# A change to a kernel

A Trainium2 kernel in raw Bass. Each change is traced through the code before it is run; then its result is given, and at the end why.

## The inputs

The reference program's inputs, by name, type and shape:

~~~text
x: float32 [4, 512, 512]
fside_BxS2xS2_0: float32 [4, 512, 512]
ctx_1024: float32 [4, 512, 256]
L0_attn_w_qa: float32 [512, 384]
L0_attn_q_norm_w: float32 [384]
L0_attn_w_qb: float32 [384, 3072]
L0_attn_w_kva: float32 [512, 192]
L0_attn_kv_norm_w: float32 [128]
L0_attn_w_kvb: float32 [128, 4096]
L0_attn_w_o: float32 [2048, 512]
L0_ffn_router_w: float32 [8, 512]
L0_ffn_w1: float32 [8, 512, 128]
L0_ffn_w2: float32 [8, 128, 512]
L0_ffn_w3: float32 [8, 512, 128]
~~~

## The kernel

This version passes the check below. Parts that the changes do not touch are left out, as marked.

~~~python
import concourse.bass as bass
from concourse import mybir
from contextlib import ExitStack
import math
B, L, D = 4, 512, 512
P = 128
TB = L // P
NT = B * TB
DC = D // P
H, DN, DR, DV = 16, 128, 64, 128
QL, KVL = 384, 128
QC = QL // P
# ... lines 13 to 20 left out
def decoder_layer(nc, x, fside, ctxw, w_qa, q_norm_w, w_qb, w_kva, kv_norm_w, w_kvb, w_o,
# ... lines 22 to 28 left out
    def at(t, off, n):
        return t[:, off:off + n] if isinstance(off, int) else t[:, bass.ds(off, n)]
    x1_dram = nc.dram_tensor("x_after_attention", (B, L, D), fp32, kind="Internal").ap()
    with es:
# ... lines 33 to 36 left out
        scal = es.enter_context(nc.sbuf_tensor("scal", [P, 40], fp32))
        banks = [es.enter_context(nc.psum_tensor(f"bank{i}", [P, 512], fp32)) for i in range(8)]
        half = scal[:, 0:4]
# ... lines 40 to 53 left out
        arena = es.enter_context(nc.sbuf_tensor("arena", [P, ARENA], fp32))
# ... lines 55 to 151 left out
        def rows_of(par, first, n, rows, tile):
            v = at(arena16, place_of(par) + first, n).rearrange("p (a q) -> p a q", a=rows)
            return v[:, :, tile * P:(tile + 1) * P] if isinstance(tile, int) else v[:, :, bass.ds(tile * P, P)]
        def part_ct(par, tile):
            return rows_of(par, 0, CT_N, 2 * (QC + 1), tile)
        def part_cn(par, tile):
            return rows_of(par, CT_N, CN_N, 2, tile)
        def part_kr(par, tile):
            return rows_of(par, CT_N + CN_N, KR_N, 3, tile)
        def ct(par, hl, chunk, tok, n):
            return at(arena16, place_of(par) + ((hl * 4 + chunk) * L + tok), n)
        def cn(par, hl, tile):
            return at(arena16, place_of(par) + (CT_N + (hl * TB + tile) * P), P)
        def kr(par, kind, tok, n):
            return at(arena16, place_of(par) + (CT_N + CN_N + kind * L + tok), n)
        def wq(hl, chunk, head):
            return at(WQ, (hl * QC + chunk) * H * DN + head * DN, DN)
        def wr(hl, chunk, pair):
            return at(WR, (hl * QC + chunk) * H * DR + pair * 2 * DR, 2 * DR)
        def wo(hl, head):
            return at(WO, head * (2 * D) + hl * D, D)
        def ot(gpar, hl, head, tok, n):
            return at(OT, gpar * (2 * GH * L) + head * L + (hl * GH) * L + tok, n)
        def qn(h, hl, tok, n):
            return QN[:, (h * 2 + hl) * L + tok:(h * 2 + hl) * L + tok + n]
        def qr(par, kind, tok, n):
            return QR[:, (par * 3 + kind) * L + tok:(par * 3 + kind) * L + tok + n]
        def pt(hp, hl, kt, q, n):
            o = ((hp * 2 + hl) * TB + kt) * L + q
            return PT[:, o:o + n]
        def walk(eng, pair):
            def prep_of(d):
                n = d + TB
                return n, (n >> 2) & 1, n & 3
            for d in range(3):
                for j in range(2):
                    pair(2 * d + j, j, first=(d + j == 0), prep=prep_of(d))
            with eng.Fori(3, 12) as d:
                prep = prep_of(d)
                for j in range(2):
                    pair(d * 2 + j, j, prep=prep)
            with eng.Fori(12, 15) as d:
                for j in range(2):
                    pair(d * 2 + j, j)
            for j in range(2):
                pair(30 + j, j, last=(j == 1))
        PROJECT = {(0, 6): (4, range(0, 4)), (1, 0): (5, range(4, 6)), (1, 3): (5, range(6, 8)),
                   (1, 5): (4, range(0, 1)), (1, 6): (4, range(1, 5)), (0, 0): (5, range(5, 8))}
        ADD = {(1, 4): 5, (0, 1): 5}
        def started(q):
            return not (isinstance(q, int) and q < 0)
        XALL_AT = XA_AT - (B - 1) * TB * D
        XALL = arena[:, XALL_AT:XALL_AT + NT * D]
        place[0] = 0
        WF = [take(TB * D) for _ in range(2)]
        WC = [take(TB * INNER) for _ in range(2)]
        W1S = take(E * D)
        assert place[0] <= early_free
        W3S = take(E * D)
        W1B, W3B, W2B = (take(E * D, bf16) for _ in range(3))
        moe = place[0]
        NX = [take(TB * D) for _ in range(2)]
        HF = [take(TB * D) for _ in range(2)]
        WSB = [take(D) for _ in range(1)]
        assert place[0] <= XALL_AT
        place[0] = XALL_AT + NT * D
        ones = take(P)
        SG = [take(TB * INNER) for _ in range(2)]
        AG = [take(TB * INNER) for _ in range(2)]
        QX = [take(TB * D, bf16) for _ in range(2)]
        QXT = [take(DC * L, bf16) for _ in range(2)]
        QWT = [take(DC * L, bf16) for _ in range(2)]
        DIAG = [take(2 * D) for _ in range(2)]
        WSB.append(take(D))
        RWN = take(D)
        RT = take(DC * E)
        sm = [take(100) for _ in range(2)]
        AMT = [t[:, 0:32] for t in sm]
        AM = [t[:, 32:40] for t in sm]
        SS, RS = [t[:, 40:44] for t in sm], [t[:, 44:48] for t in sm]
# ... lines 232 to 237 stand in the diff
        XT32, XTB = take(D), take(D, bf16)
        MSG = take(E * FF)
        MH = take(E * FF, bf16)
        MHT = take(E * FF, bf16)
        ms = take(100)
        m6, mmv, mcar, meps, mrs = ms[:, 0:6], ms[:, 6:8], ms[:, 8:9], ms[:, 9:10], ms[:, 10:11]
        SCO, MX, IXF, IOTA, WV, WV2 = (ms[:, 16 + 8 * k:24 + 8 * k] for k in range(6))
        IX = ms[:, 64:72].bitcast(u32)
        DZ, EZ, DEN, P1, P2, mcar2 = (ms[:, 72 + k:73 + k] for k in range(6))
        (wf_in, wc_in, w1_in, w3_in, w2_in, rw_in, w_cast) = (
            sem(n) for n in ("wf_in", "wc_in", "w1_in", "w3_in", "w2_in", "rw_in", "w_cast"))
        x_in = [sem(f"x_in{b}") for b in range(B - 1)]
        late_const = sem("late_const")
        q_stat, q_agg, q_var, q_rstd, q_norm = (sem(n) for n in ("q_stat", "q_agg", "q_var", "q_rstd", "q_norm"))
        c_t, c_max, c_own, c_pow, c_diag, c_bc = (sem(n) for n in ("c_t", "c_max", "c_own", "c_pow", "c_diag", "c_bc"))
        x_q, x_t, x_te, w_q, w_t, w_te = (sem(n) for n in ("x_q", "x_t", "x_te", "w_q", "w_t", "w_te"))
        qx_r, qw_r, v_diag, v_bc, v_own, l_mm, l_out = (
            sem(n) for n in ("qx_r", "qw_r", "v_diag", "v_bc", "v_own", "l_mm", "l_out"))
        w_row, s_row, w_scaled, qx_c, qw_c, x_own, w_own = (
            sem(n) for n in ("w_row", "s_row", "w_scaled", "qx_c", "qw_c", "x_own", "w_own"))
        act_s, act_m, wsb_made, x2_made = sem("act_s"), sem("act_m"), sem("wsb_made"), sem("x2_made")
        rt_t, rt_made = sem("rt_t"), sem("rt_made")
        m_stat, m_agg, m_var, m_rstd, m_norm, m_t, m_t32, m_tb = (
            sem(n) for n in ("m_stat", "m_agg", "m_var", "m_rstd", "m_norm", "m_t", "m_t32", "m_tb"))
        m_sc, m_own, m_dz, m_ez, m_w = (sem(n) for n in ("m_sc", "m_own", "m_dz", "m_ez", "m_w"))
        m_x, m_silu, m_h, m_ht, m_hte, m_y, m_out, y_out = (
            sem(n) for n in ("m_x", "m_silu", "m_h", "m_ht", "m_hte", "m_y", "m_out", "y_out"))
        LIN = ((D, 0), (INNER, 1))
        def batch_of(r, u):
            return (r * 2 + (u + B - 1)) & (B - 1)
        def layer_of(r, l, u):
            return r * 4 + (l * 2 + u)
        def xall(n):
            return at(XALL, n * D, D)
        def later_sync(sp):
            def load_weights(u, l, b, after=None):
                w, s, done = ((fside, WF, wf_in), (ctxw, WC, wc_in))[l]
                if after is not None:
                    sp.wait_ge(w_q, after * TB + TB)
                    sp.wait_ge(done, 32)
                sp.dma_start(s[u].rearrange("p (t n) -> p t n", t=TB),
                             w[b].rearrange("(t p) n -> p t n", p=P)).then_inc(done, 16)
            sp.wait_ge(qn_mm, 2 * NPAIR)
            for l in range(2):
                for u in range(2):
                    load_weights(u, l, batch_of(0, u))
            for c in range(DC):
                sp.dma_start(W1S.rearrange("p (c e f) -> p c e f", c=DC, e=E)[:, c],
                             w1[:, c * P:(c + 1) * P, :].rearrange("e p f -> p e f")).then_inc(w1_in, 16)
            sp.wait_ge(y_added, NPAIR)
            for b in range(B - 1):
                sp.dma_start(at(XALL, b * TB * D, TB * D).rearrange("p (t n) -> p t n", t=TB),
                             x1_dram[b].rearrange("(t p) n -> p t n", p=P)).then_inc(x_in[b], 16)
            sp.dma_start(RWN[0:E, :], router_w).then_inc(rw_in, 16)
            for c in range(DC):
                sp.dma_start(W3S.rearrange("p (c e f) -> p c e f", c=DC, e=E)[:, c],
                             w3[:, c * P:(c + 1) * P, :].rearrange("e p f -> p e f")).then_inc(w3_in, 16)
            sp.wait_ge(w_cast, 1)
            sp.dma_start(W1S.rearrange("p (e n) -> p e n", e=E), w2.rearrange("e p n -> p e n")).then_inc(w2_in, 16)
            for l in range(2):
                for u in range(2):
                    load_weights(u, l, batch_of(1, u), layer_of(0, l, u))
            with sp.Fori(0, NT) as n:
                sp.wait_ge(m_out, n + 1)
                sp.dma_start(out.rearrange("b l n -> (b l) n")[bass.ds(n * P, P), :], xall(n)).then_inc(y_out, 16)
            sp.wait_ge(y_out, 16 * NT)
        def later_pool(pool):
            pool.wait_ge(y_added, NPAIR)
            pool.memset(ones, 1.0).then_inc(late_const, 1)
            with pool.Fori(0, B // 2) as r:
                for u in range(2):
                    pool.wait_ge(q_var, r * 2 + u + 1)
                    pool.tensor_tensor(qrs, qeps, half, ALU.pow).then_inc(q_rstd, 1)
                for wid, l in LIN:
                    nc_ = wid // P
                    for u in range(2):
                        pool.wait_ge(c_max, layer_of(r, l, u) + 1)
                        pool.tensor_tensor(SS[u][:, 0:nc_], AM[u][:, 0:nc_], phalf[:, 0:nc_], ALU.pow).then_inc(c_pow, 1)
                    for u in range(2):
                        li = layer_of(r, l, u)
                        W = WF[u] if l == 0 else WC[u]
                        pool.wait_ge(s_row, li + 1)
                        for t in range(TB):
# ... lines 321 to 326 stand in the diff
                                pool.wait_ge(act_s, (r * 2 + u) * TB + t + 1)
                                pool.tensor_tensor(AG[u][:, t * INNER:(t + 1) * INNER],
                                                   SG[u][:, t * INNER:(t + 1) * INNER],
                                                   HF[u][:, t * D + INNER:(t + 1) * D], ALU.mult).then_inc(act_m, 1)
            pool.wait_ge(l_out, B * 2 * TB)
# ... lines 332 to 342 stand in the diff
            act.wait_ge(w1_in, DC * 16)
            act.activation(W1B, W1S, ACT.Copy).then_inc(w_cast, 1)
            act.wait_ge(w3_in, DC * 16)
            act.activation(W3B, W3S, ACT.Copy).then_inc(w_cast, 1)
            def quantised(r, l, u, kind):
                wid, li = LIN[l][0], layer_of(r, l, u)
                c = wid // P
                made, rounded, tr, te, dst = ((x_q, qx_r, x_t, x_te, QXT), (w_q, qw_r, w_t, w_te, QWT))[kind]
                stride = wid if kind == 0 else D
                rows = (NX[u] if l == 0 else AG[u]) if kind == 0 else HF[u]
                for t in range(TB):
                    act.wait_ge(made, li * TB + t + 1)
                    act.activation(QX[u][:, t * D:t * D + wid], rows[:, t * stride:t * stride + wid], ACT.Copy,
                                   bias=-ROUND).then_inc(rounded, 1)
                for t in range(TB):
                    act.wait_ge(tr, li * TB + t + 1)
                    act.activation(dst[u].rearrange("p (c q) -> p c q", c=DC)[:, 0:c, t * P:(t + 1) * P],
                                   bankb[4 * u + t % 2][:, 0:wid].rearrange("p (c q) -> p c q", c=c),
                                   ACT.Copy).then_inc(te, 1)
            def silu(r, u):
                for t in range(TB):
                    act.wait_ge(l_out, layer_of(r, 0, u) * TB + t + 1)
                    act.activation(SG[u][:, t * INNER:(t + 1) * INNER], HF[u][:, t * D:t * D + INNER], ACT.Silu)\
                        .then_inc(act_s, 1)
            with act.Fori(0, B // 2) as r:
                for l in range(2):
                    for u in range(2):
                        wid, li = LIN[l][0], layer_of(r, l, u)
                        act.wait_ge(v_bc, li * 2 + 2)
                        act.activation(WSB[u][:, 0:wid], banks[4 * u + 3][:, 0:wid], ACT.Copy).then_inc(s_row, 1)
                    for kind in range(2):
                        for u in range(2):
                            quantised(r, l, u, kind)
                    for u in range(2):
                        act.wait_ge(w_row, layer_of(r, l, u) + 1)
                        act.activation(WSB[u], banks[4 * u + 2][:, :], ACT.Copy).then_inc(wsb_made, 1)
                    if l == 0:
                        for u in range(2):
                            silu(r, u)
            act.wait_ge(w2_in, 16)
            act.activation(W2B, W1S, ACT.Copy).then_inc(w_cast, 1)
            def front(n):
                act.wait_ge(m_t, n + 1)
                act.activation(XTB, banks[0][:, :], ACT.Copy).then_inc(m_tb, 1)
                act.activation(XT32, banks[0][:, :], ACT.Copy).then_inc(m_t32, 1)
            def silus(n):
                act.wait_ge(m_x, n + 1)
                for k in range(2):
                    last = act.activation(MSG[:, k * 512:(k + 1) * 512], banks[2 + k][:, :], ACT.Silu)
                last.then_inc(m_silu, 1)
            def evac(n):
                act.wait_ge(m_ht, n + 1)
                act.activation(MHT, bankb[6], ACT.Copy).then_inc(m_hte, 1)
            front(0)
            silus(0)
            front(1)
            with act.Fori(1, NT - 1) as n:
                silus(n)
                evac(n - 1)
                front(n + 1)
            silus(NT - 1)
            evac(NT - 2)
            evac(NT - 1)
        def later_dve(dve):
            def chain(sem_, turn, per):
                k = [0]
                def link(ins):
                    k[0] += 1
                    assert k[0] <= per
                    ins.then_inc(sem_, 1)
                    dve.wait_ge(sem_, turn * per + k[0])
                return link
            def norm_batch(r, u):
                s = r * 2 + u
                X = at(XALL, batch_of(r, u) * TB * D, TB * D)
                for t in range(TB):
                    last = dve.bn_stats(q6[:, 6 * t:6 * t + 6], xall(batch_of(r, u) * TB + t))
                last.then_inc(q_stat, 1)
                dve.wait_ge(q_stat, s + 1)
                dve.memset(qcar, 0.0)
                for t in range(TB):
                    last = dve.bn_aggr(qmv[:, 2 * t:2 * t + 2], q6[:, 6 * t:6 * t + 6])
                last.then_inc(q_agg, 1)
                dve.wait_ge(q_agg, s + 1)
                dve.tensor_scalar(qeps, qmv.rearrange("p (t a) -> p t a", a=2)[:, :, 1], 1e-5, None, ALU.add)\
                    .then_inc(q_var, 1)
                dve.wait_ge(q_rstd, s + 1)
                for t in range(TB):
                    dve.tensor_scalar(NX[u][:, t * D:(t + 1) * D], xall(batch_of(r, u) * TB + t),
                                      qmv[:, 2 * t:2 * t + 1], qrs[:, t:t + 1], ALU.subtract, ALU.mult)\
                        .then_inc(q_norm, 1)
            def scales(r, l, u):
                wid, li = LIN[l][0], layer_of(r, l, u)
                c = wid // P
                link = chain(c_own, li, 5)
                am = AM[u]
                for t in range(2 * TB):
                    a = (TB + t if t < TB else t - TB) * 4
                    dve.wait_ge(c_t, li * 2 * TB + t + 1)
                    dve.tensor_reduce(AMT[u][:, a:a + c], banks[4 * u + t % 2][:, 0:wid].rearrange("p (c q) -> p c q", c=c),
                                      AX.X, ALU.max, apply_absolute_value=True).then_inc(c_bc, 1)
                dve.wait_ge(c_bc, li * 2 * TB + 2 * TB)
                for k in range(2):
                    last = dve.tensor_reduce(am[:, 4 * k:4 * k + c],
                                             AMT[u][:, 16 * k:16 * k + 16].rearrange("p (t c) -> p c t", c=4)[:, 0:c],
                                             AX.X, ALU.max)
                link(last)
                link(dve.tensor_scalar(am, am, 1e-6, None, ALU.max))
                link(dve.reciprocal(am[:, 4:4 + c], am[:, 4:4 + c]))
                dve.tensor_tensor(am[:, 0:c], am[:, 0:c], am[:, 4:4 + c], ALU.mult).then_inc(c_max, 1)
                dve.wait_ge(c_pow, li + 1)
                link(dve.tensor_scalar(SS[u][:, 0:c], SS[u][:, 0:c], 1e-6, None, ALU.max))
                link(dve.reciprocal(RS[u][:, 0:c], SS[u][:, 0:c]))
                for k, v in ((0, RS[u]), (1, SS[u])):
                    for q in range(c):
                        last = dve.tensor_scalar(DIAG[u][:, k * D + q * P:k * D + (q + 1) * P], identf[:, :],
                                                 v[:, q:q + 1], None, ALU.mult)
                last.then_inc(c_diag, 1)
            def quantise(r, l, u, kind):
                wid, li = LIN[l][0], layer_of(r, l, u)
                vlink = chain(*((x_own, w_own)[kind], li, (4, 3)[kind]))
                src = (NX[u] if l == 0 else AG[u]) if kind == 0 else (WF[u] if l == 0 else WC[u])
                dst, sc, made = ((src, XM[u], x_q), (HF[u], WM[u], w_q))[kind]
                m3 = src.rearrange("p (t n) -> p t n", t=TB)
                d3 = dst.rearrange("p (t n) -> p t n", t=TB)
                iv = IV[u]
                if kind == 0:
                    dve.wait_ge(v_bc, li * 2 + 1)
                    for t in range(TB):
                        last = dve.tensor_tensor(d3[:, t, 0:wid], m3[:, t, :], banks[4 * u + 2][:, 0:wid], ALU.mult)
                    vlink(last)
                else:
                    dve.wait_ge(w_scaled, li + 1)
                vlink(dve.tensor_reduce(sc, d3[:, :, 0:wid], AX.X, ALU.max, apply_absolute_value=True))
                vlink(dve.tensor_scalar(sc, sc, 1e-6, 1.0 / QMAX, ALU.max, ALU.mult))
                vlink(dve.reciprocal(iv, sc))
                for t in range(TB):
                    dve.tensor_scalar(d3[:, t, 0:wid], d3[:, t, 0:wid], iv[:, t:t + 1], ROUND,
                                      ALU.mult, ALU.add).then_inc(made, 1)
                if kind == 1:
                    for q in range(TB):
                        last = dve.tensor_scalar(DIAG[u][:, q * P:(q + 1) * P], identf[:, :], WM[u][:, q:q + 1],
                                                 None, ALU.mult)
                    last.then_inc(v_diag, 1)
            def clip(r, l, u, kind):
                wid, li = LIN[l][0], layer_of(r, l, u)
                rounded, done = ((qx_r, qx_c), (qw_r, qw_c))[kind]
                q = QX[u].rearrange("p (t n) -> p t n", t=TB)[:, :, 0:wid]
                dve.wait_ge(rounded, li * TB + TB)
                dve.tensor_scalar(q, q, QMAX, -QMAX, ALU.min, ALU.max).then_inc(done, 1)
            def outputs(r, l, u):
                li = layer_of(r, l, u)
                dve.wait_ge(wsb_made, li + 1)
                dve.wait_ge(qw_r, li * TB + TB)
                for t in range(TB):
                    dve.wait_ge(l_mm, li * TB + t + 1)
# ... lines 499 to 505 stand in the diff
            dve.wait_ge(late_const, 1)
            with dve.Fori(0, B // 2) as r:
                for u in range(2):
                    if u == 1:
                        for b in range(B - 1):
                            dve.wait_ge(x_in[b], 16)
                    norm_batch(r, u)
                for l in range(2):
                    for u in range(2):
                        scales(r, l, u)
                    quantise(r, l, 0, 0)
                    quantise(r, l, 1, 0)
                    clip(r, l, 0, 0)
                    quantise(r, l, 0, 1)
                    clip(r, l, 1, 0)
                    quantise(r, l, 1, 1)
                    clip(r, l, 0, 1)
                    clip(r, l, 1, 1)
# ... lines 524 to 540 stand in the diff
                link(dve.tensor_copy(SCO, banks[1][:, 0:E]))
                dve.memset(mcar2, 0.0)
                link(dve.max(MX, SCO))
                dve.tensor_tensor(DZ, MX[:, 1:2], MX[:, 0:1], ALU.subtract).then_inc(m_dz, 1)
                link(dve.max_index(IX, MX, SCO))
                link(dve.tensor_copy(IXF, IX))
                dve.wait_ge(m_ez, n + 1)
                link(dve.tensor_scalar(DEN, EZ, 1.0, None, ALU.add))
                link(dve.reciprocal(P1, DEN))
                link(dve.tensor_tensor(P2, P1, EZ, ALU.mult))
                dve.tensor_scalar(WV, IOTA, IXF[:, 0:1], P1, ALU.is_equal, ALU.mult)
                dve.tensor_scalar(WV2, IOTA, IXF[:, 1:2], P2, ALU.is_equal, ALU.mult).then_inc(m_w, 1)
                dve.wait_ge(m_w, 2 * n + 1)
                dve.tensor_tensor(WV, WV, WV2, ALU.add).then_inc(m_w, 1)
            def gate(n):
                dve.wait_ge(m_silu, n + 1)
                dve.wait_ge(m_w, 2 * n + 2)
                if not (isinstance(n, int) and n == 0):
                    dve.wait_ge(m_ht, n)
                for e in range(E):
                    o = (e % 4) * FF
                    last = dve.scalar_tensor_tensor(out=MH[:, e * FF:(e + 1) * FF],
                                                    in0=banks[4 + e // 4][:, o:o + FF], scalar=WV[:, e:e + 1],
                                                    in1=MSG[:, e * FF:(e + 1) * FF], op0=ALU.mult, op1=ALU.mult)
                last.then_inc(m_h, 1)
            def add_out(n):
                dve.wait_ge(m_y, n + 1)
                dve.tensor_tensor(xall(n), banks[7][:, :], xall(n), ALU.add).then_inc(m_out, 1)
            dve.wait_ge(late_const, 2)
            dve.wait_ge(rt_t, 1)
            dve.tensor_copy(RT, banks[7][:, 0:DC * E]).then_inc(rt_made, 1)
            norm(0)
# ... lines 573 to 584 stand in the diff
        def later_pe(pe):
            def channels(r, l, u):
                wid, li = LIN[l][0], layer_of(r, l, u)
                W, src = (WF[u], NX[u]) if l == 0 else (WC[u], AG[u])
                pe.wait_ge(wf_in if l == 0 else wc_in, 32 * r + 32)
                if l == 1:
                    pe.wait_ge(l_out, (li - 1) * TB)
                for t in range(2 * TB):
                    if t >= TB:
                        pe.wait_ge(q_norm if l == 0 else act_m, (r * 2 + u) * TB + t - TB + 1)
                    if t >= 2:
                        pe.wait_ge(c_bc, li * 2 * TB + t - 1)
                    for q in range(wid // P):
                        a = (W if t < TB else src)[:, (t % TB) * wid + q * P:(t % TB) * wid + (q + 1) * P]
                        last = pe.transpose(banks[4 * u + t % 2][:, q * P:(q + 1) * P], a, identf[:, :])
                    last.then_inc(c_t, 1)
            def spread(r, l, u):
                wid, li = LIN[l][0], layer_of(r, l, u)
                pe.wait_ge(c_diag, li + 1)
                for k in range(2):
                    pe.matmul(banks[4 * u + 2 + k][:, 0:wid], ones, DIAG[u][:, k * D:k * D + wid],
                              start=True, stop=True).then_inc(v_bc, 1)
            def quantised_t(r, l, u, kind):
                wid, li = LIN[l][0], layer_of(r, l, u)
                clipped, done, te = ((qx_c, x_t, x_te), (qw_c, w_t, w_te))[kind]
                for t in range(TB):
                    if t == 0:
                        pe.wait_ge(clipped, li + 1)
                    if t >= 2:
                        pe.wait_ge(te, li * TB + t - 1)
                    elif kind == 1:
                        pe.wait_ge(x_te, li * TB + TB)
                    for q in range(wid // P):
                        last = pe.transpose(bankb[4 * u + t % 2][:, q * P:(q + 1) * P],
                                            QX[u][:, t * D + q * P:t * D + (q + 1) * P], identb[:, :])
                    last.then_inc(done, 1)
            def layer(r, l, u):
                c, li = LIN[l][0] // P, layer_of(r, l, u)
                pe.wait_ge(v_diag, li + 1)
                pe.matmul(banks[4 * u + 2][:, :], ones, DIAG[u][:, 0:D], start=True, stop=True).then_inc(w_row, 1)
                pe.wait_ge(w_te, li * TB + TB)
                for t in range(TB):
                    if t >= 2:
                        pe.wait_ge(l_out, li * TB + t - 1)
                    for q in range(c):
                        last = pe.matmul(banks[4 * u + t % 2][:, :], QXT[u][:, q * L + t * P:q * L + (t + 1) * P],
                                         QWT[u][:, q * L:(q + 1) * L], start=(q == 0), stop=(q == c - 1))
                    last.then_inc(l_mm, 1)
            pe.wait_ge(late_const, 1)
            with pe.Fori(0, B // 2) as r:
                for l in range(2):
                    for u in range(2):
                        channels(r, l, u)
                    for u in range(2):
                        spread(r, l, u)
                    for kind in range(2):
                        for u in range(2):
                            quantised_t(r, l, u, kind)
                    for u in range(2):
                        layer(r, l, u)
            pe.wait_ge(rw_in, 16)
            pe.wait_ge(x2_made, B)
            for q in range(DC):
                last = pe.transpose(banks[7][:, q * E:(q + 1) * E], RWN[0:E, q * P:(q + 1) * P], identf[0:E, 0:E])
            last.then_inc(rt_t, 1)
            pe.wait_ge(rt_made, 1)
            pe.wait_ge(w_cast, 3)
            def front(n):
                pe.wait_ge(m_norm, n + 1)
                if not (isinstance(n, int) and n == 0):
                    pe.wait_ge(m_t32, n)
                for q in range(DC):
                    last = pe.transpose(banks[0][:, q * P:(q + 1) * P], MXT[:, q * P:(q + 1) * P], identf[:, :])
# ... lines 658 to 663 stand in the diff
                last.then_inc(m_sc, 1)
            def up(n):
                pe.wait_ge(m_tb, n + 1)
                if not (isinstance(n, int) and n == 0):
                    pe.wait_ge(m_h, n)
                for w, bank in ((W1B, 2), (W3B, 4)):
                    for k in range(2):
                        for q in range(DC):
                            o = q * E * FF + k * 512
                            last = pe.matmul(banks[bank + k][:, :], XTB[:, q * P:(q + 1) * P], w[:, o:o + 512],
                                             start=(q == 0), stop=(q == DC - 1))
                last.then_inc(m_x, 1)
            def hidden_t(n):
                pe.wait_ge(m_h, n + 1)
                for e in range(E):
                    last = pe.transpose(bankb[6][:, e * FF:(e + 1) * FF], MH[:, e * FF:(e + 1) * FF], identb[:, :])
                last.then_inc(m_ht, 1)
            def down(n):
                pe.wait_ge(m_hte, n + 1)
                if not (isinstance(n, int) and n == 0):
                    pe.wait_ge(m_out, n)
                for e in range(E):
                    last = pe.matmul(banks[7][:, :], MHT[:, e * FF:(e + 1) * FF], W2B[:, e * D:(e + 1) * D],
                                     start=(e == 0), stop=(e == E - 1))
                last.then_inc(m_y, 1)
            front(0)
            router(0)
            up(0)
            front(1)
            router(1)
            with pe.Fori(1, NT - 1) as n:
                up(n)
                hidden_t(n - 1)
                front(n + 1)
                down(n - 1)
                router(n + 1)
            up(NT - 1)
            hidden_t(NT - 2)
            down(NT - 2)
            hidden_t(NT - 1)
            down(NT - 1)
        block = es.enter_context(nc.Block())
        @block.sync
        def _(sp):
            def load_xa(b):
                src = x[b] if isinstance(b, int) else x[bass.ds(b, 1)].rearrange("a l n -> (a l) n")
                sp.dma_start(XA.rearrange("p (t n) -> p t n", t=TB),
                             src.rearrange("(t p) n -> p t n", p=P)).then_inc(xa_in, 16)
            sp.dma_start(SA.rearrange("p (c n) -> p c n", c=DC)[:, :, 0:QL],
                         w_qa.rearrange("(c p) n -> p c n", p=P)).then_inc(wa_in, 16)
            sp.dma_start(SA.rearrange("p (c n) -> p c n", c=DC)[:, :, QL:AW],
                         w_kva.rearrange("(c p) n -> p c n", p=P)).then_inc(wa_in, 16)
            load_xa(0)
            sp.dma_start(qnw, q_norm_w.rearrange("(c p) -> p c", p=P), allow_slow_non_contiguous=True).then_inc(nw_in, 16)
            sp.dma_start(knw, kv_norm_w.rearrange("(c p) -> p c", p=P), allow_slow_non_contiguous=True).then_inc(nw_in, 16)
            sp.dma_start(SK, w_kvb).then_inc(wk_in, 16)
            sp.dma_start(ROPE, rope_tab).then_inc(tab_in, 16)
            sp.dma_start(SB.rearrange("p (c n) -> p c n", c=QC),
                         w_qb.rearrange("(c p) n -> p c n", p=P)).then_inc(wb_in, 16)
            sp.dma_start(SO.rearrange("p (h n) -> p h n", h=H),
                         w_o.rearrange("(h p) n -> p h n", p=P)).then_inc(wo_in, 16)
            def load_xt(n):
                if not (isinstance(n, int) and n == TB):
                    sp.wait_ge(xn_made, n)
                xf = x.rearrange("b l n -> (b l) n")
                src = xf[n * P:(n + 1) * P, :] if isinstance(n, int) else xf[bass.ds(n * P, P), :]
                sp.dma_start(XT, src).then_inc(xt_in, 16)
            def store_xa(b):
                sp.wait_ge(y_added, 8 * b + 8)
                dst = x1_dram[b] if isinstance(b, int) else x1_dram[bass.ds(b, 1)].rearrange("a l n -> (a l) n")
                sp.dma_start(dst.rearrange("(t p) n -> p t n", p=P),
                             XA.rearrange("p (t n) -> p t n", t=TB)).then_inc(xa_out, 16)
                sp.wait_ge(xa_out, 16 * b + 16)
            for d in range(4):
                load_xt(TB + d)
            with sp.Fori(1, 3) as b:
                load_xt(4 * b + 4)
                load_xt(4 * b + 5)
                load_xt(4 * b + 6)
                store_xa(b - 1)
# ... lines 744 to 749 left out
        def _(pool):
            pool.memset(half, -0.5).then_inc(const_made, 1)
# ... lines 752 to 763 left out
            def prep_rstd(n):
                pool.wait_ge(ln_var, n + 1)
                pool.tensor_tensor(rstd, veps, half[:, 0:1], ALU.pow).then_inc(ln_rstd, 1)
            def prep_norm(n):
                pool.wait_ge(sv_made, n + 1)
                pool.tensor_tensor(srq, sv, half[:, 0:2], ALU.pow).then_inc(srq_pow, 1)
# ... lines 770 to 773 left out
            def rope_sum(i):
                pool.wait_ge(r_rot, i + 1)
                pool.tensor_tensor(RT1, RT1, RT2, ALU.add).then_inc(r_sum, 1)
# ... lines 777 to 809 left out
        def _(act):
            act.preload_act_table_set("exp_and_others")
            def split_head(h, hp):
# ... lines 813 to 822 left out
                for kv in range(2):
                    last = act.activation(HK[:, hp * 512 + kv * 256:hp * 512 + kv * 256 + P],
                                          at(SK, h * 256 + kv * P, P), ACT.Copy, scale=ainv[:, 1 + kv:2 + kv])
                last.then_inc(hw_hi, 1)
            def split_out(h, hp):
                if not (isinstance(h, int) and h < 2):
                    act.wait_ge(hw_o, h - 1)
                act.activation(HO[:, hp * 1024:hp * 1024 + D], at(SO, h * D, D), ACT.Copy,
# ... lines 831 to 841 left out
            def all_heads():
# ... lines 843 to 848 left out
                with act.Fori(0, H // 2 - 1) as hh:
# ... lines 850 to 854 left out
                with act.Fori(H // 2 - 1, H // 2) as hh:
# ... lines 856 to 974 left out
        def _(dve):
# ... lines 976 to 1000 left out
            def split_head(h, hp):
# ... lines 1002 to 1013 left out
                for kv in range(2):
                    o = hp * 512 + kv * 256
                    last = dve.scalar_tensor_tensor(out=HK[:, o + P:o + 2 * P], in0=at(SK, h * 256 + kv * P, P),
# ... lines 1017 to 1019 left out
            def split_out(h, hp):
                dve.wait_ge(ho_hi, h + 1)
                o = hp * 1024
                dve.scalar_tensor_tensor(out=HO[:, o + D:o + 2 * D], in0=at(SO, h * D, D), scalar=ainv[:, 4:5],
# ... lines 1024 to 1035 left out
            def all_heads():
# ... lines 1037 to 1042 left out
                with dve.Fori(0, H // 2 - 1) as hh:
# ... lines 1044 to 1048 left out
                with dve.Fori(H // 2 - 1, H // 2) as hh:
# ... lines 1050 to 1052 left out
            def prep_ln(n):
# ... lines 1054 to 1064 left out
                dve.tensor_scalar(veps, mv[:, 1:2], 1e-5, None, ALU.add).then_inc(ln_var, 1)
# ... lines 1066 to 1072 left out
            def prep_var(n):
                dve.wait_ge(sq_done, n + 1)
                dve.tensor_scalar(sv[:, 0:1], ssq[:, 0:1], ua2[:, 0:1], 1e-6, ALU.mult, ALU.add)
                dve.tensor_scalar(sv[:, 1:2], ssq[:, 1:2], ua2[:, 1:2], 1e-6, ALU.mult, ALU.add).then_inc(sv_made, 1)
# ... lines 1077 to 1079 left out
            def prep_rope(n, tile):
                ps = banks[Y_BANK]
                dve.wait_ge(sq_done, n + 1)
                cos = at(ROPE, tile * 2 * DR, DR)
                sin0 = at(ROPE, (TB + tile) * 2 * DR, DR // 2)
                sin1 = at(ROPE, (TB + tile) * 2 * DR + DR // 2, DR // 2)
# ... lines 1086 to 1090 left out
            def prep_rope_sum(n):
                dve.wait_ge(kr_own, 4 * n + 1)
                dve.tensor_tensor(KF[:, 0:DR], KF[:, 0:DR], KF[:, DR:2 * DR], ALU.add).then_inc(kr_own, 1)
# ... lines 1094 to 1116 left out
            def row_max(G, g):
                n = ((g & 3) + 1) * P
                dve.wait_ge(s_mm, G + 1)
                dve.tensor_reduce(NEGM[:, g % 2:g % 2 + 1], banks[S_BANKS[g % 2]][:, 0:n], AX.X, ALU.max,
# ... lines 1121 to 1161 left out
            def add_y(q):
                dve.wait_ge(y_mm, q + 1)
                dve.wait_ge(xa_in, 16 * (q >> 3) + 16)
                xa = at(XA, (q & 3) * D, D)
                dve.scalar_tensor_tensor(out=xa, in0=banks[Y_BANK][:, :], scalar=sc_y, in1=xa, op0=ALU.mult,
                                         op1=ALU.add).then_inc(y_added, 1)
# ... lines 1168 to 1210 left out
            def largest(dst, src):
                return dve.tensor_reduce(dst, src, AX.X, ALU.max, apply_absolute_value=True)
# ... lines 1213 to 1241 left out
            dve.tensor_reduce(amax[:, 3:4], amaxq, AX.X, ALU.max)
# ... lines 1243 to 1257 left out
        def _(pe):
# ... lines 1259 to 1289 left out
            def all_heads():
# ... lines 1291 to 1294 left out
                with pe.Fori(1, H // 2 - 1) as hh:
# ... lines 1296 to 1298 left out
                with pe.Fori(H // 2 - 1, H // 2) as hh:
# ... lines 1300 to 1523 left out
~~~

## The check

Each version is built for the chip and then run in the instruction-level simulator with its race detector on. The run must end, and the outputs must be finite and agree with the reference within bounds. A version can fail by a data race, a semaphore race, a deadlock, NaN or inf, wrong values, a read of memory that it has not written, or a refusal by the build. The simulator fills memory that was never written with NaN and refuses most reads of bytes that still belong to an earlier tile.

## Change 1, to the kernel above

~~~diff
--- before.py
+++ after.py
@@ -232,6 +232,7 @@
         XM, WM = [t[:, 48:52] for t in sm], [t[:, 52:56] for t in sm]
         IV = [t[:, 56:60] for t in sm]
         q6, qmv, qcar = sm[0][:, 60:84], sm[1][:, 60:68], sm[1][:, 68:69]
+        pcar = sm[0][:, 84:85]
         qeps, qrs = sm[1][:, 70:74], sm[1][:, 74:78]
         place[0] = moe
         MXT = take(D)
@@ -321,6 +322,11 @@
                             last = pool.tensor_tensor(HF[u][:, t * D:t * D + wid], W[:, t * wid:(t + 1) * wid],
                                                       WSB[u][:, 0:wid], ALU.mult)
                         last.then_inc(w_scaled, 1)
+                    if l == 1:
+                        pool.wait_ge(l_out, layer_of(r, 1, 0) * TB + TB)
+                        pool.tensor_tensor(pcar, half[:, 0:1], half[:, 0:1], ALU.mult)
+                        X = at(XALL, batch_of(r, 0) * TB * D, TB * D)
+                        pool.tensor_tensor(X, X, HF[0], ALU.add).then_inc(x2_made, 1)
                     if l == 0:
                         for u in range(2):
                             for t in range(TB):
@@ -332,11 +338,21 @@
             for e in range(E):
                 last = pool.memset(IOTA[:, e:e + 1], float(e))
             last.then_inc(late_const, 1)
-            with pool.Fori(0, NT) as n:
+            def rstd_of(n):
                 pool.wait_ge(m_var, n + 1)
                 pool.tensor_tensor(mrs, meps, half[:, 0:1], ALU.pow).then_inc(m_rstd, 1)
+            def second(n):
                 pool.wait_ge(m_dz, n + 1)
                 pool.tensor_tensor(EZ, eone, DZ, ALU.pow).then_inc(m_ez, 1)
+            rstd_of(0)
+            second(0)
+            rstd_of(1)
+            rstd_of(2)
+            second(1)
+            with pool.Fori(1, NT - 2) as n:
+                rstd_of(n + 2)
+                second(n + 1)
+            second(NT - 1)
         def later_act(act):
             act.preload_act_table_set("silu_and_others")
             act.wait_ge(y_added, NPAIR)
@@ -499,7 +515,7 @@
                     dve.scalar_tensor_tensor(out=HF[u][:, t * D:(t + 1) * D], in0=banks[4 * u + t % 2][:, :],
                                              scalar=XM[u][:, t:t + 1], in1=WSB[u], op0=ALU.mult,
                                              op1=ALU.mult).then_inc(l_out, 1)
-                if l == 1:
+                if l == 1 and u == 1:
                     dve.wait_ge(l_out, li * TB + TB)
                     X = at(XALL, batch_of(r, u) * TB * D, TB * D)
                     dve.tensor_tensor(X, X, HF[u], ALU.add).then_inc(x2_made, 1)
@@ -524,17 +540,21 @@
                     for u in range(2):
                         outputs(r, l, u)
             dve.wait_ge(x2_made, B)
-            def norm(n):
+            def stats(n):
                 dve.bn_stats(m6, xall(n)).then_inc(m_stat, 1)
                 dve.wait_ge(m_stat, n + 1)
                 dve.memset(mcar, 0.0)
                 dve.bn_aggr(mmv, m6).then_inc(m_agg, 1)
                 dve.wait_ge(m_agg, n + 1)
                 dve.tensor_scalar(meps, mmv[:, 1:2], 1e-5, None, ALU.add).then_inc(m_var, 1)
+            def apply(n):
                 dve.wait_ge(m_rstd, n + 1)
                 if not (isinstance(n, int) and n == 0):
                     dve.wait_ge(m_t, n)
                 dve.tensor_scalar(MXT, xall(n), mmv[:, 0:1], mrs, ALU.subtract, ALU.mult).then_inc(m_norm, 1)
+            def norm(n):
+                stats(n)
+                apply(n)
             def route(n):
                 link = chain(m_own, n, 7)
                 dve.wait_ge(m_sc, n + 1)
@@ -573,12 +593,17 @@
             route(0)
             norm(1)
             gate(0)
+            norm(2)
             route(1)
-            with dve.Fori(1, NT - 1) as n:
-                norm(n + 1)
+            with dve.Fori(1, NT - 2) as n:
                 gate(n)
+                stats(n + 2)
                 add_out(n - 1)
+                apply(n + 2)
                 route(n + 1)
+            gate(NT - 2)
+            add_out(NT - 3)
+            route(NT - 1)
             gate(NT - 1)
             add_out(NT - 2)
             add_out(NT - 1)
@@ -658,6 +683,8 @@
                 last.then_inc(m_t, 1)
             def router(n):
                 pe.wait_ge(m_t32, n + 1)
+                if not (isinstance(n, int) and n == 0):
+                    pe.wait_ge(m_own, 7 * n - 6)
                 for q in range(DC):
                     last = pe.matmul(banks[1][:, 0:E], XT32[:, q * P:(q + 1) * P], RT[:, q * E:(q + 1) * E],
                                      start=(q == 0), stop=(q == DC - 1))
~~~

### Trace

1. The diff, in order.
 - `pcar = sm[0][:, 84:85]` is a new one-column name.
 - `later_pool`, layer loop: for `l == 1` there is a wait on `l_out`, a write of `pcar`, then an add of `HF[0]` into XALL batch `batch_of(r, 0)`, incrementing `x2_made`.
 - `later_pool`, MoE: the one loop over `m_var`/`m_dz` becomes `rstd_of` and `second`, skewed (`mrs`, `EZ`, `m_rstd`, `m_ez`).
 - `outputs`: the Vector add is now only for `u == 1`.
 - `norm` is split into `stats` and `apply` (`m6`, `mmv`, `meps`, `MXT`).
 - The DVE schedule: `norm(2)` is pulled into the prologue, the loop is `Fori(1, NT - 2)`, and an epilogue is added.
 - PE `router` gains `pe.wait_ge(m_own, 7 * n - 6)` (bank 1).

2. `pcar`. `sm[0]` has 100 columns. `q6` takes 60:84, `IV` takes 56:60, and `qmv`, `qcar`, `qeps` and `qrs` sit in `sm[1]`. Column 84 is free and nothing reads it. Its source `half[:, 0:1]` is memset by Pool at the start and already read by Pool. Closed.

3. Is the Pool add legal? `X` and `HF[0]` are both fp32 SBUF views of [128, 2048], with no PSUM operand. `at` makes a `bass.ds` slice from a register value, as the DVE add did. Batches: `batch_of(r,0) = (2r+3)&3` gives 3 at r=0 and 1 at r=1; for u=1 it gives 0 and 2. The four adds cover four distinct batches.

4. Does the add see finished `HF[0]`? The wait is `layer_of(r,1,0)*4+4`: 12 at r=0, 28 at r=1. DVE runs `outputs(r,1,0)` before `outputs(r,1,1)`, and each adds 4 to `l_out`. After li=2 the total is 12, after li=6 it is 28. Exact.

5. Who else touches these bytes?
 - `X` batch 1 was loaded by DMA under `x_in[1]`. DVE waited on it before its u=1 norm at r=0, well before the `l_out` increment Pool waits for. Batch 3 is XA; Pool waited `y_added` at NPAIR.
 - DVE's `norm_batch` reads of the same batch precede those `l_out` increments in DVE order and through the `q_norm` chain. `norm_batch(1,*)` reads only batches 1 and 2 and does not touch batch 3, which Pool may still be adding.
 - `HF[0]` is next written by Pool's own scaling at r=1, after the add on the same queue. Between the two, DVE waits `q_rstd`, which Pool increments at r=1 after the add, and Pool's scaling comes after its wait on `c_max`, which DVE increments after that. DVE's `quantise` writes `HF[0]` only after `w_scaled`. Closed.

6. Is `x2_made`, now raised by two engines, a semaphore race? DVE gives 2 and Pool gives 2. The two waits, on DVE and PE, are both for `B` = 4, so every increment is needed whichever lands last. No intermediate value is awaited. Closed.

7. Does the Pool wait deadlock? At l=1 Pool has already issued both `w_scaled` items. DVE's `outputs(r,1,0)` needs PE, ACT and those, nothing later from Pool. At r=1 DVE waits `q_rstd`; Pool reaches it after the add, whose wait is already met. Closed.

8. Overlay with the MoE names. From `moe`: MXT 512, XT32 512, XTB 256, MSG 1024, MH 512, MHT 512, ms 100 = 3428 words, taking `E*FF` = 1024. The two `NX` buffers hold 4096, so `HF[0]` is not overlaid, and DVE starts only after `x2_made` 4. Pool's IOTA memsets follow its adds and `l_out` 32. Closed.

9. Pool order against DVE order in MoE. DVE increments: var0, dz0, var1, var2, dz1, then for n=1..13 var(n+2), dz(n+1), then dz15. Pool: rstd0, second0, rstd1, rstd2, second1, then rstd(n+2), second(n+1) for n=1..13, then second(15). They match item by item, with 16 of each.

10. Can `mrs`, `mmv` or `meps` be overwritten early? `stats(n+2)` follows `apply(n+1)` on DVE, and Pool writes `mrs` only after that `m_var`. Between `stats` and `apply` stands only `add_out(n-1)`, which touches bank 7 and `xall(n-1)`; `apply` reads `xall(n+2)`. `m_agg` was waited for before. `EZ` is rewritten after `m_dz`, which follows the preceding route's reads. Closed.

11. Prologue run. `norm(2)` waits `m_t >= 2`, given by PE `front(1)`, which follows `up(0)` and needs `m_norm` 2 and `m_t32` 1. PE `router(1)` waits `m_own >= 1`, given by `route(0)`. `route(1)` needs `m_sc` 2. All met.

12. Trip n=1. `gate(1)`: `m_silu` 2 from `up(1)` (`m_h` 1 is given), `m_w` 4 from `route(1)`, `m_ht` 1 from `hidden_t(0)`. `add_out(0)`: PE passes `front(2)` because `m_norm` is 3, then `down(0)`. `apply(3)`: `m_t` 3 given by `front(2)`. `route(2)`: `router(2)` needs `m_own` 8, the first link of `route(1)`. Middle trip 7 is the same: `front(8)` needs `m_norm` 9 (`apply(8)` in trip 6), and `router(8)` needs 50, while `route(7)` brought the count to 56.

13. Last trips. n=13: `apply(15)` needs `m_t` 15 from `front(14)`, `route(14)` needs `router(14)`. Epilogue: `gate(14)` from `up(14)`; `add_out(13)` needs `down(13)` after `front(15)`, with `m_norm` 16 and `m_out` 13 given. `route(15)` needs `router(15)`, `m_own` 99 against 105. `gate(15)` needs `up(15)` with `m_h` 15 and `m_ht` 15. `add_out(14)` and `add_out(15)` follow `down`. No cycle; 16 outputs are made.

14. Bank 1. With `norm` running ahead, `front(n+1)` no longer implies that `route(n)` has read bank 1, so could `router(n+1)` overwrite scores under the copy? `link` calls in `route`: SCO, MX, IX, IXF, DEN, P1, P2 = 7. Wait `7n-6` is `7(n-1)+1`, exactly the SCO copy of `route(n-1)`, the only bank 1 read. The new wait closes it.

15. Other single buffers. `MXT`: `apply(n)` waits `m_t >= n`. `XT32`/`XTB`: ACT `front(n+1)` waits on PE `front(n+1)`, issued after `router(n)` and `up(n)`; matmuls complete in order. `WV`: `gate(n)` precedes `route(n+1)` on DVE everywhere, the epilogue included. `MH`, `MSG` and banks 2 to 5 keep their `m_ht` and `m_h` waits. Closed.

16. Forecast. No fault was found. The riskiest new access is the early router write to bank 1, closed by `pe.wait_ge(m_own, 7 * n - 6)`; next is the Pool add, closed by its `l_out` wait and by both waits, on DVE and PE, being for all four `x2_made`. The version should pass.

Verdict before the run: it passes the check (chance of passing: 89 in 100).

### Result

The version passed the check.

## Why change 1 passed

A near version failed with a data race:

~~~text
PsumBankConflict: PSUM bank conflict (core 0): PE WRITE(bank1) and the earlier DVE READ(bank1) both use PSUM bank 1, partitions 0-31, and nothing orders them: the earlier instruction is DVE instruction #2588 and engine PE is only synchronized with DVE instructions through #2587.
Prior Instruction I-5498 : DVE TensorCopy wait:S[m_sc]>=2 out=[dt.float32@arena_set+23824:[[52200, 128], [1, 8]]] in=[dt.float32@bank1_set:[[512, 128], [1, 8]]]  update:S[m_own]++1
[cut]
~~~

From that version to this one:

~~~diff
--- before.py
+++ after.py
@@ -684,4 +684,6 @@
             def router(n):
                 pe.wait_ge(m_t32, n + 1)
+                if not (isinstance(n, int) and n == 0):
+                    pe.wait_ge(m_own, 7 * n - 6)
                 for q in range(DC):
                     last = pe.matmul(banks[1][:, 0:E], XT32[:, q * P:(q + 1) * P], RT[:, q * E:(q + 1) * E],
~~~

The change moves `norm(2)` ahead of `route(1)`, and in the loop `apply(n + 2)` ahead of `route(n + 1)`. Before it, `norm(n + 1)` followed `route(n)` on DVE. PE's `pe.wait_ge(m_norm, n + 1)` in `front` therefore also implied that the scores in bank 1 had been copied, and `router` came after `front`. That implied order is gone, and PE's `m_h` and `m_out` waits only reach gates and adds that DVE issues before the route in question.

The line that restores it is `pe.wait_ge(m_own, 7 * n - 6)`. `route` makes seven `link` calls, and the first is `link(dve.tensor_copy(SCO, banks[1][:, 0:E]))`, the only read of bank 1. The wait equals 7(n-1)+1, the copy of `route(n-1)`: 8 for `router(2)`, 99 for `router(15)`.

The near version lacks just this wait. Its message names a DVE TensorCopy with `S[m_sc]>=2`, which is the copy in `route(1)`, against a PE write to bank1, likely `router(2)`. PE was synchronized only through #2587, one instruction short of #2588. The rule comes from the message; the Trainium skill's PSUM page likewise makes a TensorE write and a VectorE read of one bank and quadrant at once a hardware error.

The trace in hindsight. The forecast was right. Step 14 decided it: it asked whether `router(n+1)` could overwrite scores under the copy, counted seven links and matched 7n-6 to the SCO copy. The near version's run confirms that hazard. The recounts hold: `l_out` 12 and 28, `m_own` 8, 50 of 56 and 99 of 105, 3428 words against 4096, and the Pool and DVE orders in step 9. The pass settles, for the simulator, the doubts over the Pool add, the shared `x2_made` and the deadlock in steps 4 to 7 and 9 to 13. Step 5's "Batch 3 is XA" and step 8's sizes rest partly on left-out definitions.

To carry over. When a software pipeline moves a producer step ahead of a consumer on one engine, check which buffers another engine reused safely only because of the old order. For each, count the replacement wait to the exact increment of the last read.
